# A change to a kernel

A Trainium2 kernel in raw Bass. Each change is traced through the code before it is run; then its result is given, and at the end why.

## The inputs

The reference program's inputs, by name, type and shape:

~~~text
x: float32 [6250, 256]
src: int32 [100000]
dst: int32 [100000]
L0_gnn_W_self: float32 [256, 256]
L0_gnn_W_neigh: float32 [256, 256]
L0_gnn_b: float32 [256]
L0_ffn_gamma: float32 [256]
L0_ffn_beta: float32 [256]
L0_ffn_Wr: float32 [256, 8]
L0_ffn_br: float32 [8]
L0_ffn_W1: float32 [8, 256, 512]
L0_ffn_b1: float32 [8, 512]
L0_ffn_W2: float32 [8, 512, 256]
L0_ffn_b2: float32 [8, 256]
~~~

## The kernel

This version passes the check below. Parts that the changes do not touch are left out, as marked.

~~~python
from contextlib import ExitStack
import concourse.bass as bass
from concourse import mybir
P = 128
F32 = mybir.dt.float32
I32 = mybir.dt.int32
ALU = mybir.AluOpType
ACT = mybir.ActivationFunctionType
AX = mybir.AxisListType
EPS = 1e-5
GT = 4
GS = 4
LC = 7
XS = 3
LOWEST = -3.0e38
def build(nc, x, src, dst, w_self, w_neigh, b_gnn, gamma, beta, w_r, b_r, w1, b1, w2, b2, out):
    NP, D = x.shape
    NB = NP // P
    NT = src.shape[1]
    NG = NT // GT
    NI = NG // GS
    DK = D // P
    NE, _, H = w1.shape
    HK = H // P
    R = D + 2
    NJ = (2 * NP + NE * (P - 1)) // P
    LC_N = NB // LC
    assert NB % LC == 0 and NG % GS == 0 and NI == NB and NJ % XS == 0 and NB * NE <= 512
    table = nc.dram_tensor("feature_table", [NP, D], F32, kind="Internal").ap()
    slots = nc.dram_tensor("slot_rows", [NJ * P, R], F32, kind="Internal").ap()
    with ExitStack() as ctx:
        def sb(name, shape, dt=F32):
            return ctx.enter_context(nc.sbuf_tensor(name, shape, dt))
        def sem(name):
            return ctx.enter_context(nc.semaphore(name))
        bank = [ctx.enter_context(nc.psum_tensor(f"bank{i}", [P, 512], F32)) for i in range(8)]
        res = sb("res", [P, NB, D])
        w2_sb = res[:, :, :].rearrange("p b d -> p (b d)")[:, 0:HK * NE * D].rearrange("p (k e d) -> p k e d", k=HK, e=NE)
        WF = max(NB * D, NE * DK * H + NE * H)
        feat_region = sb("feat_region", [P, WF])
        feat = feat_region[:, 0:NB * D].rearrange("p (b d) -> p b d", d=D)
        w1_sb = feat_region[:, 0:NE * DK * H].rearrange("p (k e h) -> p k e h", k=DK, e=NE)
        b1_sb = feat_region[:, NE * DK * H:NE * DK * H + NE * H].rearrange("p (e h) -> p e h", e=NE)
        agg = sb("agg", [P, NB + 1, R])
        ring = sb("ring", [P, GS * GT, R])
        pool_a = ring[:, :, :].rearrange("p a r -> p (a r)")
        onehot = sb("onehot", [P, GS, GT, P])
        onehot_flat = onehot[:, :, :, :].rearrange("p a b c -> p (a b c)")
        ws_sb = sb("ws_sb", [P, DK, D])
        wn_sb = sb("wn_sb", [P, DK, D])
        bg_sb = sb("bg_sb", [1, D])
        wr_sb = sb("wr_sb", [P, DK, NE])
        br_sb = sb("br_sb", [P, NE])
        gb_sb = sb("gb_sb", [P, 2, DK])
        ident = sb("ident", [P, P])
        upper = sb("upper", [P, P])
        ones = sb("ones", [P, P])
        zrow = sb("zrow", [P, 1, R])
# ... lines 59 to 62 left out
        idx = sb("idx", [P, GS, GT], I32)
        dst_i = sb("dst_i", [P, NT], I32)
        inside = sb("inside", [P, NT])
# ... lines 66 to 70 left out
        base_f = in_first[0:1, :]
        in_second = sb("in_second", [P, NG])
        n_missed = sb("n_missed", [P, 2])
        missed_i = sb("missed_i", [1, 1], I32)
        stats = sb("stats", [P, NB, 6])
# ... lines 76 to 83 stand in the diff
        def be(t, n):
            return t[:, n * BE:(n + 1) * BE].rearrange("p (b e) -> p b e", e=NE)
        edge_f = target
        logits, choice1 = be(inside, 0), be(inside, 1)
        choice2, work = be(target, 0), be(target, 1)
        both, total = be(missed, 0), be(missed, 1)
        incl = sb("incl", [P, NB, NE])
# ... lines 91 to 98 left out
        tiles_i = sb("tiles_i", [P, NE], I32)
        tiles_f = sb("tiles_f", [P, NE])
        tiles_c = sb("tiles_c", [P, NE])
        offset = sb("offset", [P, NE])
        reach = onehot_flat[0:1, 0:NJ * NE].rearrange("p (j e) -> p j e", e=NE)
# ... lines 104 to 118 stand in the diff
        x_in = [sem(f"x_in{c}") for c in range(LC_N)]
        w2_in = sem("w2_in")
        w1_in = sem("w1_in")
        b2_in = sem("b2_in")
# ... lines 123 to 138 left out
        gathered = [sem(f"gathered{q}") for q in range(GS)]
        hot_ready = sem("hot_ready")
        summed = [sem(f"summed{q}") for q in range(GS)]
        added = [sem(f"added{q}") for q in range(GS)]
        f_staged = sem("f_staged")
        f_turned = sem("f_turned")
        f_copied = sem("f_copied")
        f_product = sem("f_product")
        res_added = sem("res_added")
        m_idx = sem("m_idx")
        m_gathered = sem("m_gathered")
        m_hot = sem("m_hot")
# ... lines 151 to 170 stand in the diff
        plan_ready = sem("plan_ready")
# ... lines 172 to 187 stand in the diff
        gate_pe = sem("gate_pe")
        gate_act = sem("gate_act")
        block = ctx.enter_context(nc.Block())
        def rows(t):
            return t.rearrange("(b p) d -> p b d", p=P)
        x_v, table_v, out_v = rows(x), rows(table), rows(out[0:NP, :])
        slots_v = slots.rearrange("(j p) r -> j p r", p=P)
        @block.sync
        def _(sp):
            sp.dma_start(dst_i[:, :], dst).then_inc(dst_in, 16)
            for c in range(LC_N):
                s = slice(c * LC, (c + 1) * LC)
                sp.dma_start(res[:, s, :], x_v[:, s, :]).then_inc(x_in[c], 16)
            sp.dma_start(src_sb[:, :], src).then_inc(src_in, 16)
            sp.dma_start(ws_sb[:, :, :], w_self.rearrange("(k p) n -> p k n", p=P)).then_inc(small_in, 16)
            sp.dma_start(wn_sb[:, :, :], w_neigh.rearrange("(k p) n -> p k n", p=P)).then_inc(small_in, 16)
            sp.dma_start(bg_sb[:, :], b_gnn).then_inc(small_in, 16)
            sp.dma_start(wr_sb[:, :, :], w_r.rearrange("(k p) n -> p k n", p=P)).then_inc(small_in, 16)
            sp.dma_start(br_sb[:, :], b_r.broadcast_to([P, NE])).then_inc(small_in, 16)
            sp.dma_start(gb_sb[:, 0, :], gamma).then_inc(small_in, 16)
            sp.dma_start(gb_sb[:, 1, :], beta).then_inc(small_in, 16)
            for c in range(LC_N):
                s = slice(c * LC, (c + 1) * LC)
                sp.wait_ge(feat_ready, (c + 1) * LC)
                sp.dma_start(table_v[:, s, :], feat[:, s, :]).then_inc(table_out, 16)
            sp.wait_ge(zeroed, 3)
            NZ = NJ // 7
            for c in range(7):
                sp.dma_start(slots.rearrange("(c j p) r -> c p j r", p=P, c=7)[c],
                             zrow[:, :, :].broadcast_to([P, NZ, R])).then_inc(slots_zero, 16)
            sp.wait_ge(f_staged, NB)
            sp.wait_ge(table_out, 16 * LC_N)
            for k in range(DK):
                sp.dma_start(w1_sb[:, k, :, :], w1[:, k * P:(k + 1) * P, :].rearrange("e p h -> p e h")).then_inc(w1_in, 16)
            sp.dma_start(b1_sb, b1.broadcast_to([P, NE * H]).rearrange("p (e h) -> p e h", e=NE)).then_inc(w1_in, 16)
            sp.wait_ge(deg_ready, 1)
            sp.dma_start(b2_sb, b2.broadcast_to([P, NE * D]).rearrange("p (e d) -> p e d", e=NE)).then_inc(b2_in, 16)
            sp.dma_start(out[NP:NP + P, :], zrow[:, 0, 0:D]).then_inc(x1_out, 16)
            sp.wait_ge(st1_ready, NB + 1)
            for c in range(LC_N):
                s = slice(c * LC, (c + 1) * LC)
                sp.dma_start(out_v[:, s, :], res[:, s, :]).then_inc(x1_out, 16)
            sp.wait_ge(z_ready, NB)
            sp.wait_ge(x1_out, 16 * (LC_N + 1))
# ... lines 232 to 241 stand in the diff
            pool.memset(ones[:, :], 1.0).then_inc(consts, 1)
            pool.iota(iota[:, :], [[1, P]], base=0, channel_multiplier=0, allow_small_or_imprecise_dtypes=True).then_inc(consts, 1)
            pool.iota(iota_p[:, :], [[0, 1]], base=0, channel_multiplier=1, allow_small_or_imprecise_dtypes=True).then_inc(consts, 1)
            pool.iota(node_no[:, :], [[P, NB]], base=0, channel_multiplier=1, allow_small_or_imprecise_dtypes=True).then_inc(consts, 1)
            pool.iota(iota_j[:, :], [[1, NJ]], base=0, channel_multiplier=0, allow_small_or_imprecise_dtypes=True).then_inc(consts, 1)
            pool.wait_ge(consts, 1)
            pool.affine_select(out=ident[:, :], in_=ones[:, :], compare_op=ALU.is_equal, fill=0.0,
# ... lines 249 to 252 left out
            pool.iota(zrow[:, 0, D + 1:R], [[0, 1]], base=NP, channel_multiplier=1, allow_small_or_imprecise_dtypes=True).then_inc(zeroed, 1)
            pool.memset(ring[:, :, D:D + 1], 1.0).then_inc(ring_ones, 1)
            pool.memset(agg[:, :, :], 0.0).then_inc(agg_zero, 1)
            pool.wait_ge(agg_zero, 1)
            pool.sem_inc(zeroed, 1)
            pool.wait_ge(table_out, 16 * LC_N)
# ... lines 259 to 265 stand in the diff
                                                bass.IndirectOffsetOnAxis(idx[:, q, t:t + 1], 0)).then_inc(gathered[q], 16)
# ... lines 267 to 282 stand in the diff
                if k == 1:
                    pool.wait_ge(p2_set, 1)
                for b in range(NB):
# ... lines 286 to 303 stand in the diff
                for b in range(c * LC, (c + 1) * LC):
                    act.activation(feat[:, b, :], res[:, b, :], ACT.Identity, bias=nmr[:, b:b + 1],
                                   scale=rstd[:, b:b + 1]).then_inc(feat_ready, 1)
            act.wait_ge(feat_ready, NB)
# ... lines 308 to 330 stand in the diff
                act.activation(agg[:, bass.ds(b, 1), 0:D], res[:, bass.ds(b, 1), :], ACT.Identity,
# ... lines 332 to 361 stand in the diff
            pe.wait_ge(miss_sum, 1)
# ... lines 363 to 390 stand in the diff
            with pe.If(n_miss > 0):
                with pe.Fori(0, NT) as t:
                    pe.wait_ge(m_gathered, 16 * (t + 1))
# ... lines 394 to 420 stand in the diff
            pe.wait_ge(plan_ready, 1)
# ... lines 422 to 453 stand in the diff
                ins.then_inc(chain, 1)
                dve.wait_ge(chain, links[0])
            def scale_and_shift(lo, hi, n):
                dve.tensor_scalar(rstd[:, lo:hi], mv[:, lo:hi, 1], EPS, None, ALU.add).then_inc(var_ready, 1)
                dve.wait_ge(root_ready, n)
                link(dve.reciprocal(rstd[:, lo:hi], rstd[:, lo:hi]))
                return dve.scalar_tensor_tensor(out=nmr[:, lo:hi], in0=mv[:, lo:hi, 0], scalar=-1.0,
                                                in1=rstd[:, lo:hi], op0=ALU.mult, op1=ALU.mult)
            dve.wait_ge(dst_in, 16)
            dve.tensor_copy(base_f, dst_i[0:1, :].rearrange("p (g t) -> p g t", t=GT)[:, :, 0]).then_inc(base_ready, 1)
            for c in range(LC_N):
                dve.wait_ge(x_in[c], 16)
                for b in range(c * LC, (c + 1) * LC):
                    last = dve.bn_stats(stats[:, b, :], res[:, b, :])
                link(last)
                for b in range(c * LC, (c + 1) * LC):
                    last = dve.bn_aggr(mv[:, b, :], stats[:, b, :])
                link(last)
# ... lines 472 to 474 left out
            link(dve.tensor_copy(base_i[:, :], bank[6][:, 0:NG]))
            by_group = inside[:, :].rearrange("p (g t) -> p g t", t=GT)
            link(dve.tensor_tensor(by_group, dst_i[:, :].rearrange("p (g t) -> p g t", t=GT),
                                   base_i[:, :].unsqueeze(2).broadcast_to([P, NG, GT]), ALU.subtract))
            link(dve.tensor_scalar(missed[:, :], inside[:, :], 0.0, None, ALU.is_ge))
            link(dve.tensor_scalar(target[:, :], inside[:, :], float(P), None, ALU.is_lt))
            link(dve.tensor_tensor(inside[:, :], missed[:, :], target[:, :], ALU.mult))
            link(dve.tensor_scalar(target[:, :], inside[:, :], -1.0, 1.0, ALU.mult, ALU.add))
            link(dve.tensor_reduce(n_missed[:, 0:1], target[:, :], AX.X, ALU.add))
            dve.sem_inc(miss_sum, 1)
            link(dve.scalar_tensor_tensor(out=missed[:, :], in0=dst_i[:, :], scalar=1.0, in1=target[:, :],
                                          op0=ALU.add, op1=ALU.mult))
            link(dve.tensor_scalar(missed[:, :], missed[:, :], -1.0, None, ALU.add))
            link(dve.tensor_scalar(dst_i[:, :], dst_i[:, :], P - 1, None, ALU.bitwise_and))
            link(dve.scalar_tensor_tensor(out=target[:, :], in0=dst_i[:, :], scalar=1.0, in1=inside[:, :],
                                          op0=ALU.add, op1=ALU.mult))
            link(dve.tensor_scalar(target[:, :], target[:, :], -1.0, None, ALU.add))
            link(dve.tensor_scalar(block_i[:, :], base_i[0:1, :], 7, None, ALU.arith_shift_right))
            link(dve.tensor_scalar(base_i[:, :], base_i[:, :], P - 1, None, ALU.bitwise_and))
            link(dve.tensor_scalar(in_second[:, :], base_i[:, :], iota_p[:, 0:1], None, ALU.is_gt))
            link(dve.tensor_scalar(in_first[:, :], in_second[:, :], -1.0, 1.0, ALU.mult, ALU.add))
            dve.wait_ge(miss_bc, 1)
# ... lines 497 to 514 stand in the diff
                                                    in1=a, op0=ALU.mult, op1=ALU.add)
                last.then_inc(added[q], 1)
            with dve.Fori(0, NI) as i:
                one_hots(i, 0)
                for q in range(GS):
# ... lines 520 to 552 stand in the diff
            link(last)
            scale_and_shift(0, NB, LC_N + 1).then_inc(st1_ready, 1)
            with dve.Fori(0, NB) as b:
                dve.wait_ge(z_ready, b + 1)
                dve.bn_stats(stats[:, bass.ds(b, 1), :].rearrange("p o d -> p (o d)"),
                             agg[:, bass.ds(b, 1), 0:D].rearrange("p o d -> p (o d)")).then_inc(st2_ready, 1)
            dve.wait_ge(st2_ready, NB)
            for b in range(NB):
# ... lines 561 to 570 stand in the diff
            def choose(values, top, choice):
                link(dve.tensor_reduce(top, values, AX.X, ALU.max))
                link(dve.tensor_tensor(choice, values, over_e(top), ALU.is_lt))
                link(dve.scalar_tensor_tensor(out=choice, in0=choice, scalar=float(NE), in1=iota_e, op0=ALU.mult, op1=ALU.add))
# ... lines 575 to 577 left out
            link(dve.tensor_scalar(work, choice1, -1.0, 1.0, ALU.mult, ALU.add))
            link(dve.tensor_tensor(work, work, logits, ALU.mult))
            link(dve.scalar_tensor_tensor(out=work, in0=choice1, scalar=LOWEST, in1=work, op0=ALU.mult, op1=ALU.add))
            choose(work, v2[:, :], choice2)
            link(dve.tensor_tensor(both, choice1, choice2, ALU.add))
            dve.tensor_tensor(v2[:, :], v2[:, :], v1, ALU.subtract).then_inc(chosen, 1)
            dve.wait_ge(chosen, 2)
            dve.tensor_scalar(v1, p2[:, :], 1.0, None, ALU.add).then_inc(chosen, 1)
            dve.wait_ge(chosen, 3)
            link(dve.reciprocal(p1[:, :], v1))
            link(dve.tensor_tensor(p2[:, :], p2[:, :], p1[:, :], ALU.mult))
            dve.wait_ge(counted, 2)
            link(dve.tensor_copy(total, bank[7][:, 0:BE].rearrange("p (b e) -> p b e", e=NE)))
            ones_b = ones[:, 0:NB]
            for e in range(NE):
                last = dve.tensor_tensor_scan(incl[:, :, e], ones_b, total[:, :, e], 0.0, ALU.mult, ALU.add)
            link(last)
            link(dve.tensor_scalar(tiles_i[:, :], incl[:, NB - 1, :], float(P - 1), None, ALU.add))
            link(dve.tensor_scalar(tiles_i[:, :], tiles_i[:, :], 7, None, ALU.arith_shift_right))
            link(dve.tensor_copy(tiles_f[:, :], tiles_i[:, :]))
            link(dve.tensor_tensor_scan(tiles_c[:, :], ones[:, 0:NE], tiles_f[:, :], 0.0, ALU.mult, ALU.add))
            link(dve.tensor_tensor(offset[:, :], tiles_c[:, :], tiles_f[:, :], ALU.subtract))
            link(dve.tensor_tensor(work, incl[:, :, :], total, ALU.subtract))
            link(dve.tensor_tensor(work, work, bank[6][:, 0:BE].rearrange("p (b e) -> p b e", e=NE), ALU.add))
            link(dve.scalar_tensor_tensor(out=work, in0=offset[:, :].unsqueeze(1).broadcast_to([P, NB, NE]), scalar=float(P),
                                          in1=work, op0=ALU.mult, op1=ALU.add))
            for k, choice in ((0, choice1), (1, choice2)):
                link(dve.tensor_tensor(total, choice, work, ALU.mult))
                link(dve.tensor_reduce(slot_f[:, k, :], total, AX.X, ALU.add))
            link(dve.tensor_copy(slot_i[:, :, :], slot_f))
            link(dve.tensor_tensor(reach, iota_j[:, :].unsqueeze(2).broadcast_to([1, NJ, NE]),
                                   tiles_c[0:1, :].unsqueeze(1).broadcast_to([1, NJ, NE]), ALU.is_ge))
            link(dve.tensor_reduce(expert_f, reach, AX.X, ALU.add))
            link(dve.tensor_scalar(expert_i[:, :], expert_f, float(NE - 1), None, ALU.min))
            dve.wait_ge(xn_ready, NB)
            link(dve.tensor_copy(agg[:, 0:NB, D + 1], node_no[:, :]))
            dve.tensor_copy(agg[:, 0:NB, D], p1[:, :]).then_inc(plan_ready, 1)
            dve.wait_ge(scattered, 16 * NB)
# ... lines 616 to 642 stand in the diff
    import concourse.bacc as bacc
    from concourse.bass_utils import run_bass_kernel_spmd
    n, d = x.shape
    lc = LC * P
    n_pad = -(-n // lc) * lc
    e_pad = -(-len(src) // (P * GT * GS)) * (P * GT * GS)
# ... lines 649 to 669 left out
    got = run_bass_kernel_spmd(nc, [feeds], core_ids=[0]).results[0]["out"]
    return got[:n]
~~~

## The check

Each version is built for the chip and then run in the instruction-level simulator with its race detector on. The run must end, and the outputs must be finite and agree with the reference within bounds. A version can fail by a data race, a semaphore race, a deadlock, NaN or inf, wrong values, a read of memory that it has not written, or a refusal by the build. The simulator fills memory that was never written with NaN and refuses most reads of bytes that still belong to an earlier tile.

## Change 1, to the kernel above

~~~diff
--- before.py
+++ after.py
@@ -76,8 +76,9 @@
         mv = sb("mv", [P, NB, 2])
         rstd = sb("rstd", [P, NB])
         nmr = sb("nmr", [P, NB])
-        stage = sb("stage", [P, D])
-        stage_t = sb("stage_t", [P, DK, P])
+        stage = [sb("stage", [P, D]), onehot_flat[:, 2 * D:3 * D]]
+        stage_t = [onehot_flat[:, s * D:(s + 1) * D].rearrange("p (k t) -> p k t", k=DK) for s in range(2)]
+        stage_f = sb("stage_f", [P, DK, P])
         expert_i = sb("expert_i", [1, NJ], I32)
         BE = NB * NE
         assert 2 * BE <= NT
@@ -104,15 +105,14 @@
         iota_j = sb("iota_j", [1, NJ])
         expert_f = in_first[0:1, 0:NJ]
         b2_sb = pool_a[:, 0:NE * D].rearrange("p (e d) -> p e d", e=NE)
-        a0 = NE * D
-        hid = pool_a[:, a0:a0 + 2 * H].rearrange("p (s h) -> p s h", s=2)
-        assert a0 + 2 * H <= GS * GT * R
         row = [agg[:, s, :] for s in range(XS)]
+        y_out = [agg[:, XS + s, 0:D] for s in range(XS)]
+        xt = [agg[:, 2 * XS + s, 0:D].rearrange("p (k t) -> p k t", k=DK) for s in range(XS)]
+        row_tail = [sb(f"row_tail{s}", [P, R - D]) for s in range(XS)]
         row_id = [sb(f"row_id{s}", [P, 1], I32) for s in range(XS)]
-        y_out = [agg[:, XS + s, 0:D] for s in range(XS)]
-        xt = [onehot_flat[:, s * D:(s + 1) * D].rearrange("p (k t) -> p k t", k=DK) for s in range(2)]
-        ht = [onehot_flat[:, 2 * D + s * H:2 * D + (s + 1) * H].rearrange("p (k t) -> p k t", k=HK) for s in range(1)]
-        hid2 = [hid[:, s, :] for s in range(2)]
+        hid = pool_a[:, NE * D:NE * D + H]
+        ht = pool_a[:, NE * D + H:NE * D + 2 * H].rearrange("p (k t) -> p k t", k=HK)
+        assert NE * D + 2 * H <= GS * GT * R and 3 * XS <= NB
         small_in = sem("small_in")
         dst_in = sem("dst_in")
         src_in = sem("src_in")
@@ -151,20 +151,20 @@
         m_sum = sem("m_sum")
         m_add = sem("m_add")
         deg_ready = sem("deg_ready")
-        n_staged = sem("n_staged")
-        n_turned = sem("n_turned")
-        n_copied = sem("n_copied")
-        n_product = sem("n_product")
-        x1_ready = sem("x1_ready")
+        n_staged = [sem(f"n_staged{s}") for s in range(2)]
+        n_turned = [sem(f"n_turned{s}") for s in range(2)]
+        n_copied = [sem(f"n_copied{s}") for s in range(2)]
+        n_product = [sem(f"n_product{s}") for s in range(2)]
+        x1_ready = [sem(f"x1_ready{s}") for s in range(2)]
         st1_ready = sem("st1_ready")
         z_ready = sem("z_ready")
         st2_ready = sem("st2_ready")
         xn_ready = sem("xn_ready")
-        r_staged = sem("r_staged")
-        r_turned = sem("r_turned")
-        r_copied = sem("r_copied")
-        r_product = sem("r_product")
-        logit_ready = sem("logit_ready")
+        r_staged = [sem(f"r_staged{s}") for s in range(2)]
+        r_turned = [sem(f"r_turned{s}") for s in range(2)]
+        r_copied = [sem(f"r_copied{s}") for s in range(2)]
+        r_product = [sem(f"r_product{s}") for s in range(2)]
+        logit_ready = [sem(f"logit_ready{s}") for s in range(2)]
         x1_out = sem("x1_out")
         chosen = sem("chosen")
         counted = sem("counted")
@@ -172,16 +172,18 @@
         scattered = sem("scattered")
         p2_set = sem("p2_set")
         row_in = [sem(f"row_in{s}") for s in range(XS)]
+        row_free = sem("row_free")
         t_done = sem("t_done")
         xt_ready = sem("xt_ready")
         h_done = sem("h_done")
-        hb_ready = sem("hb_ready")
+        h_biased = sem("h_biased")
         gelu_done = sem("gelu_done")
         gt_done = sem("gt_done")
         ht_ready = sem("ht_ready")
         y_done = sem("y_done")
-        y_ready = [sem(f"y_ready{s}") for s in range(XS)]
-        id_ready = sem("id_ready")
+        y_ready = sem("y_ready")
+        y_free = sem("y_free")
+        y_biased = sem("y_biased")
         y_added = sem("y_added")
         chain = sem("chain")
         gate = sem("gate")
@@ -232,10 +234,16 @@
             for k in range(HK):
                 sp.dma_start(w2_sb[:, k, :, :], w2[:, k * P:(k + 1) * P, :].rearrange("e p d -> p e d")).then_inc(w2_in, 16)
             sp.wait_ge(scattered, 2 * 16 * NB)
-            with sp.Fori(0, NJ // XS) as i:
+            def load_row(j, s):
+                sp.dma_start(row[s], slots_v[bass.ds(j, 1), :, :].rearrange("o p r -> (o p) r")).then_inc(row_in[s], 16)
+            for s in range(XS):
+                load_row(s, s)
+            with sp.Fori(1, NJ // XS) as i:
                 for s in range(XS):
-                    sp.wait_ge(y_added, 16 * XS * i)
-                    sp.dma_start(row[s], slots_v[bass.ds(i * XS + s, 1), :, :].rearrange("o p r -> (o p) r")).then_inc(row_in[s], 16)
+                    sp.wait_ge(row_free, XS * i + s - XS + 1)
+                    load_row(XS * i + s, s)
+            for s in range(XS):
+                sp.wait_ge(row_in[s], 16 * (NJ // XS))
             sp.wait_ge(y_added, 16 * NJ)
         @block.gpsimd
         def _(pool):
@@ -259,7 +267,7 @@
             with pool.Fori(0, NI) as i:
                 for q in range(GS):
                     pool.wait_ge(idx_ready, GS * i + q + 1)
-                    pool.wait_ge(summed[q], i)
+                    pool.wait_ge(summed[q], i + 1)
                     pool.sem_inc(gate, 1)
                     for t in range(GT):
                         pool.indirect_dma_start(ring[:, q * GT + t, 0:D], None, table,
@@ -267,16 +275,24 @@
             pool.wait_ge(miss_ready, 1)
             n_miss = pool.value_load(missed_i[0:1, 0:1], min_val=0, max_val=NT * P)
             for q in range(GS):
-                pool.wait_ge(summed[q], NI)
+                pool.wait_ge(summed[q], NI + 1)
             with pool.If(n_miss > 0):
                 with pool.Fori(0, NT) as t:
-                    pool.wait_ge(m_gathered, 16 * t)
+                    pool.wait_ge(m_sum, NB * t + 1)
                     pool.tensor_copy(idx[:, 0, 0:1], src_sb[:, bass.ds(t, 1)]).then_inc(m_idx, 1)
                     pool.wait_ge(m_idx, t + 1)
-                    pool.wait_ge(m_sum, NB * t)
                     pool.sem_inc(gate, 1)
                     pool.indirect_dma_start(ring[:, 0, 0:D], None, table,
                                             bass.IndirectOffsetOnAxis(idx[:, 0, 0:1], 0)).then_inc(m_gathered, 16)
+            def staged(b, n, s):
+                pool.wait_ge(xn_ready, b + 1)
+                pool.wait_ge(r_turned[s], n + 1)
+                pool.sem_inc(gate, 1)
+                pool.tensor_copy(stage[s][:, :], agg[:, bass.ds(b, 1), 0:D].rearrange("p o d -> p (o d)")).then_inc(r_staged[s], 1)
+            staged(0, 0, 0)
+            with pool.Fori(0, NB // 2) as i:
+                staged(2 * i + 1, i, 1)
+                staged(2 * i + 2, i + 1, 0)
             pool.wait_ge(plan_ready, 1)
             pool.wait_ge(slots_zero, 16 * 7)
             for k in range(2):
@@ -286,18 +302,29 @@
                     pool.indirect_dma_start(slots, bass.IndirectOffsetOnAxis(slot_i[:, k, b:b + 1], 0),
                                             agg[:, b, :], None).then_inc(scattered, 16)
             pool.wait_ge(x1_out, 16 * (LC_N + 1))
-            with pool.Fori(0, NJ // XS) as i:
+            def add_rows(j, s):
+                pool.wait_ge(y_ready, j + 1)
+                pool.sem_inc(gate, 1)
+                pool.indirect_dma_start(out, bass.IndirectOffsetOnAxis(row_id[s][:, :], 0),
+                                        y_out[s], None, compute_op=ALU.add).then_inc(y_added, 16)
+            def added_before(j):
+                pool.wait_ge(y_added, 16 * j)
+                pool.sem_inc(y_free, 1)
+            add_rows(0, 0)
+            for j in range(1, XS):
+                added_before(j)
+                add_rows(j, j)
+            with pool.Fori(1, NJ // XS) as i:
                 for s in range(XS):
-                    pool.wait_ge(y_ready[s], i + 1)
-                    pool.wait_ge(y_added, 16 * (i * XS + s))
-                    pool.sem_inc(gate, 1)
-                    pool.indirect_dma_start(out, bass.IndirectOffsetOnAxis(row_id[s][:, :], 0),
-                                            y_out[s], None, compute_op=ALU.add).then_inc(y_added, 16)
+                    added_before(XS * i + s)
+                    add_rows(XS * i + s, s)
         @block.scalar
         def _(act):
             def root(lo, hi, n):
                 act.wait_ge(var_ready, n)
                 act.activation(rstd[:, lo:hi], rstd[:, lo:hi], ACT.Sqrt).then_inc(root_ready, 1)
+            for s in (f_copied, *n_copied):
+                act.sem_inc(s, 1)
             for c in range(LC_N):
                 root(c * LC, (c + 1) * LC, c + 1)
                 act.wait_ge(stats_ready, c + 1)
@@ -308,23 +335,31 @@
             act.wait_ge(src_in, 16)
             with act.Fori(0, NI) as i:
                 for q in range(GS):
-                    act.wait_ge(gathered[q], 16 * GT * i)
+                    act.wait_ge(summed[q], i + 1)
                     act.copy(idx[:, q, :], src_sb[:, bass.ds(i * GS * GT + q * GT, GT)]).then_inc(idx_ready, 1)
                     if q == 0:
-                        act.wait_ge(f_turned, i)
-                        act.copy(stage[:, :], feat[:, bass.ds(i, 1), :]).then_inc(f_staged, 1)
+                        act.wait_ge(f_turned, i + 1)
+                        act.copy(stage[0][:, :], feat[:, bass.ds(i, 1), :]).then_inc(f_staged, 1)
                     if q == 1:
-                        act.wait_ge(f_turned, i + 1)
-                        act.wait_ge(f_product, i)
-                        act.copy(stage_t[:, :, :], bank[4][:, 0:D].rearrange("p (k t) -> p k t", k=DK)).then_inc(f_copied, 1)
+                        act.wait_ge(f_turned, i + 2)
+                        act.wait_ge(f_product, i + 1)
+                        act.copy(stage_f[:, :, :], bank[4][:, 0:D].rearrange("p (k t) -> p k t", k=DK)).then_inc(f_copied, 1)
             act.wait_ge(deg_ready, 1)
-            act.wait_ge(f_product, NB)
-            with act.Fori(0, NB) as b:
-                act.wait_ge(n_turned, b)
-                act.activation(stage[:, :], agg[:, bass.ds(b, 1), 0:D], ACT.Copy, scale=rstd[:, bass.ds(b, 1)]).then_inc(n_staged, 1)
-                act.wait_ge(n_turned, b + 1)
-                act.wait_ge(n_product, b)
-                act.copy(stage_t[:, :, :], bank[4][:, 0:D].rearrange("p (k t) -> p k t", k=DK)).then_inc(n_copied, 1)
+            act.wait_ge(f_product, NB + 1)
+            def mean(b, n, s):
+                act.wait_ge(n_turned[s], n + 1)
+                act.activation(stage[s][:, :], agg[:, bass.ds(b, 1), 0:D], ACT.Copy, scale=rstd[:, bass.ds(b, 1)]).then_inc(n_staged[s], 1)
+            def mean_turned(n, s):
+                act.wait_ge(n_turned[s], n + 2)
+                act.wait_ge(n_product[s], n + 1)
+                act.copy(stage_t[s], bank[s][:, 0:D].rearrange("p (k t) -> p k t", k=DK)).then_inc(n_copied[s], 1)
+            mean(0, 0, 0)
+            with act.Fori(0, NB // 2) as i:
+                mean(2 * i + 1, i, 1)
+                mean_turned(i, 0)
+                mean(2 * i + 2, i + 1, 0)
+                mean_turned(i, 1)
+            mean_turned(NB // 2, 0)
             root(0, NB, LC_N + 1)
             act.wait_ge(st1_ready, NB + 1)
             with act.Fori(0, NB) as b:
@@ -332,30 +367,29 @@
                                bias=nmr[:, bass.ds(b, 1)], scale=rstd[:, bass.ds(b, 1)]).then_inc(z_ready, 1)
             root(0, NB, LC_N + 2)
             act.wait_ge(st2_ready, NB + 1)
-            act.wait_ge(z_ready, NB)
             with act.Fori(0, NB) as b:
-                act.activation(agg[:, bass.ds(b, 1), 0:D], agg[:, bass.ds(b, 1), 0:D], ACT.Identity,
-                               bias=nmr[:, bass.ds(b, 1)], scale=rstd[:, bass.ds(b, 1)]).then_inc(xn_ready, 1)
-                act.wait_ge(xn_ready, b + 1)
-                act.wait_ge(r_turned, b)
-                act.sem_inc(gate_act, 1)
-                act.activation(stage[:, :], agg[:, bass.ds(b, 1), 0:D], ACT.Copy).then_inc(r_staged, 1)
-                act.wait_ge(r_turned, b + 1)
-                act.wait_ge(r_product, b)
-                for k in range(DK):
-                    act.activation(stage_t[:, k, :], bank[4][:, k * P:(k + 1) * P], ACT.Identity,
-                                   bias=gb_sb[:, 1, k:k + 1], scale=gb_sb[:, 0, k:k + 1]).then_inc(r_copied, 1)
+                z = agg[:, bass.ds(b, 1), 0:D]
+                act.activation(z, z, ACT.Identity, bias=nmr[:, bass.ds(b, 1)], scale=rstd[:, bass.ds(b, 1)]).then_inc(xn_ready, 1)
             act.wait_ge(chosen, 1)
             act.activation(p2[:, :], v2[:, :], ACT.Exp).then_inc(chosen, 1)
             act.wait_ge(plan_ready, 1)
-            with act.Fori(0, NJ) as j:
-                act.wait_ge(hb_ready, j + 1)
-                act.activation(hid2[0], hid2[1], ACT.Gelu).then_inc(gelu_done, 1)
+            def gelu(j):
+                act.wait_ge(h_biased, j + 1)
+                act.activation(hid, hid, ACT.Gelu).then_inc(gelu_done, 1)
+            def hidden_turned(j):
                 act.wait_ge(gt_done, j + 1)
-                act.wait_ge(y_done, j)
-                act.copy(ht[0], bank[2][:, :].rearrange("p (k t) -> p k t", k=HK)).then_inc(ht_ready, 1)
+                if not isinstance(j, int) or j > 0:
+                    act.wait_ge(y_done, j)
+                act.copy(ht, bank[2][:, :].rearrange("p (k t) -> p k t", k=HK)).then_inc(ht_ready, 1)
+            gelu(0)
+            hidden_turned(0)
+            with act.Fori(1, NJ) as j:
+                gelu(j)
+                hidden_turned(j)
         @block.tensor
         def _(pe):
+            for s in (*summed, f_turned, f_product, m_sum, *n_turned, *n_product, *r_turned, *r_product):
+                pe.sem_inc(s, 1)
             pe.wait_ge(consts, 7)
             pe.wait_ge(base_ready, 1)
             pe.matmul(bank[6][:, 0:NG], ones[0:1, :], base_f, start=True, stop=True).then_inc(base_bc, 1)
@@ -363,28 +397,28 @@
             pe.matmul(bank[7][0:1, 0:1], n_missed[:, 0:1], ones[:, 0:1], start=True, stop=True).then_inc(miss_bc, 1)
             pe.wait_ge(small_in, 16 * 7)
             pe.wait_ge(ring_ones, 1)
-            def turn(n):
-                for k in range(n):
-                    last = pe.transpose(bank[4][:, k * P:(k + 1) * P], stage[:, k * P:(k + 1) * P], ident[:, :])
+            def turn(to, block):
+                for k in range(DK):
+                    last = pe.transpose(to[:, k * P:(k + 1) * P], block[:, k * P:(k + 1) * P], ident[:, :])
                 return last
             with pe.Fori(0, NI) as i:
                 for q in range(GS):
                     pe.wait_ge(hot_ready, GS * i + q + 1)
                     pe.wait_ge(gathered[q], 16 * GT * (i + 1))
-                    pe.wait_ge(added[q], i)
+                    pe.wait_ge(added[q], i + 1)
                     for t in range(GT):
                         last = pe.matmul(bank[q][:, 0:D + 1], onehot[:, q, t, :], ring[:, q * GT + t, 0:D + 1],
                                          start=(t == 0), stop=(t == GT - 1))
                     last.then_inc(summed[q], 1)
                     if q == 0:
                         pe.wait_ge(f_staged, i + 1)
-                        pe.wait_ge(f_copied, i)
-                        turn(DK).then_inc(f_turned, 1)
+                        pe.wait_ge(f_copied, i + 1)
+                        turn(bank[4], stage[0]).then_inc(f_turned, 1)
                     if q == 2:
-                        pe.wait_ge(f_copied, i + 1)
-                        pe.wait_ge(res_added, i)
+                        pe.wait_ge(f_copied, i + 2)
+                        pe.wait_ge(res_added, i + 1)
                         for k in range(DK):
-                            pe.matmul(bank[5][:, 0:D], stage_t[:, k, :], ws_sb[:, k, :], start=(k == 0), stop=False)
+                            pe.matmul(bank[5][:, 0:D], stage_f[:, k, :], ws_sb[:, k, :], start=(k == 0), stop=False)
                         pe.matmul(bank[5][:, 0:D], ones[0:1, :], bg_sb[:, :], start=False, stop=True).then_inc(f_product, 1)
             pe.wait_ge(miss_ready, 1)
             n_miss = pe.value_load(missed_i[0:1, 0:1], min_val=0, max_val=NT * P)
@@ -394,27 +428,29 @@
                     pe.sem_inc(gate_pe, 1)
                     with pe.Fori(0, NB) as w:
                         pe.wait_ge(m_hot, NB * t + w + 1)
-                        pe.wait_ge(m_add, NB * t + w)
+                        pe.wait_ge(m_add, NB * t + w + 1)
                         pe.matmul(bank[0][:, 0:D + 1], onehot[:, 0, 0, :], ring[:, 0, 0:D + 1],
                                   start=True, stop=True).then_inc(m_sum, 1)
-            with pe.Fori(0, NB) as b:
-                pe.wait_ge(n_staged, b + 1)
-                pe.wait_ge(n_copied, b)
-                turn(DK).then_inc(n_turned, 1)
-                pe.wait_ge(n_copied, b + 1)
-                pe.wait_ge(x1_ready, b)
+            def turn_block(n, s, staged, copied, turned):
+                pe.wait_ge(staged[s], n + 1)
+                pe.wait_ge(copied[s], n + 1)
+                turn(bank[s], stage[s]).then_inc(turned[s], 1)
+            def product(n, s, copied, used, weights, width, done):
+                pe.wait_ge(copied[s], n + 2)
+                pe.wait_ge(used[s], n + 1)
                 for k in range(DK):
-                    last = pe.matmul(bank[5][:, 0:D], stage_t[:, k, :], wn_sb[:, k, :], start=(k == 0), stop=(k == DK - 1))
-                last.then_inc(n_product, 1)
-            with pe.Fori(0, NB) as b:
-                pe.wait_ge(r_staged, b + 1)
-                pe.wait_ge(r_copied, DK * b)
-                turn(DK).then_inc(r_turned, 1)
-                pe.wait_ge(r_copied, DK * (b + 1))
-                pe.wait_ge(logit_ready, b)
-                for k in range(DK):
-                    last = pe.matmul(bank[5][:, 0:NE], stage_t[:, k, :], wr_sb[:, k, :], start=(k == 0), stop=(k == DK - 1))
-                last.then_inc(r_product, 1)
+                    last = pe.matmul(bank[2 + s][:, 0:width], stage_t[s][:, k, :], weights[:, k, :],
+                                     start=(k == 0), stop=(k == DK - 1))
+                last.then_inc(done[s], 1)
+            for turns, products in (((n_staged, n_copied, n_turned), (n_copied, x1_ready, wn_sb, D, n_product)),
+                                    ((r_staged, r_copied, r_turned), (r_copied, logit_ready, wr_sb, NE, r_product))):
+                turn_block(0, 0, *turns)
+                with pe.Fori(0, NB // 2) as i:
+                    turn_block(i, 1, *turns)
+                    product(i, 0, *products)
+                    turn_block(i + 1, 0, *turns)
+                    product(i, 1, *products)
+                product(NB // 2, 0, *products)
             pe.wait_ge(chosen, 3)
             pe.matmul(bank[6][:, 0:BE], upper[:, :], missed[:, 0:BE], start=True, stop=True).then_inc(counted, 1)
             pe.matmul(bank[7][:, 0:BE], ones[:, :], missed[:, 0:BE], start=True, stop=True).then_inc(counted, 1)
@@ -422,32 +458,61 @@
             pe.wait_ge(w1_in, 16 * (DK + 1))
             pe.wait_ge(w2_in, 16 * HK)
             pe.wait_ge(b2_in, 16)
-            with pe.Fori(0, NJ // XS) as i:
+            def expert_of(j):
+                return pe.value_load(expert_i[0:1, bass.ds(j, 1)], min_val=0, max_val=NE - 1)
+            def turn_rows(j, n, s):
+                pe.wait_ge(row_in[s], 16 * (n + 1))
+                if not isinstance(j, int) or j > 0:
+                    pe.wait_ge(xt_ready, j)
+                turn(bank[0], row[s]).then_inc(t_done, 1)
+            def hidden(j, s):
+                e = expert_of(j)
+                pe.wait_ge(xt_ready, j + 1)
+                if not isinstance(j, int) or j > 0:
+                    pe.wait_ge(h_biased, j)
+                for k in range(DK):
+                    last = pe.matmul(bank[1][:, :], xt[s][:, k, :], w1_sb[:, k, bass.ds(e, 1), :], start=(k == 0), stop=(k == DK - 1))
+                last.then_inc(h_done, 1)
+            def turn_hidden(j):
+                pe.wait_ge(gelu_done, j + 1)
+                if not isinstance(j, int) or j > 0:
+                    pe.wait_ge(ht_ready, j)
+                for k in range(HK):
+                    last = pe.transpose(bank[2][:, k * P:(k + 1) * P], hid[:, k * P:(k + 1) * P], ident[:, :])
+                last.then_inc(gt_done, 1)
+            def results(j):
+                e = expert_of(j)
+                pe.wait_ge(ht_ready, j + 1)
+                if not isinstance(j, int) or j > 0:
+                    pe.wait_ge(y_biased, j)
+                for k in range(HK):
+                    last = pe.matmul(bank[3][:, 0:D], ht[:, k, :], w2_sb[:, k, bass.ds(e, 1), :], start=(k == 0), stop=(k == HK - 1))
+                last.then_inc(y_done, 1)
+            def pe_step(j, n, s, peeled=False):
+                turn_hidden(j - 1)
+                s1 = (s + 1) % XS
+                turn_rows(j + 1, n + (s + 1) // XS, s1)
+                hidden(j, s)
+                results(j - 1)
+            turn_rows(0, 0, 0)
+            turn_rows(1, 0, 1)
+            hidden(0, 0)
+            for j in (1, 2):
+                pe_step(j, 0, j)
+            with pe.Fori(1, NJ // XS - 1) as i:
                 for s in range(XS):
-                    j = i * XS + s
-                    e = pe.value_load(expert_i[0:1, bass.ds(j, 1)], min_val=0, max_val=NE - 1)
-                    pe.wait_ge(row_in[s], 16 * (i + 1))
-                    pe.wait_ge(xt_ready, DK * j)
-                    for k in range(DK):
-                        last = pe.transpose(bank[0][:, k * P:(k + 1) * P], row[s][:, k * P:(k + 1) * P], ident[:, :])
-                    last.then_inc(t_done, 1)
-                    pe.wait_ge(xt_ready, DK * (j + 1))
-                    pe.wait_ge(hb_ready, j)
-                    for k in range(DK):
-                        last = pe.matmul(bank[1][:, :], xt[0][:, k, :], w1_sb[:, k, bass.ds(e, 1), :], start=(k == 0), stop=(k == DK - 1))
-                    last.then_inc(h_done, 1)
-                    pe.wait_ge(gelu_done, j + 1)
-                    pe.wait_ge(ht_ready, j)
-                    for k in range(HK):
-                        last = pe.transpose(bank[2][:, k * P:(k + 1) * P], hid2[0][:, k * P:(k + 1) * P], ident[:, :])
-                    last.then_inc(gt_done, 1)
-                    pe.wait_ge(ht_ready, j + 1)
-                    pe.wait_ge(id_ready, j)
-                    for k in range(HK):
-                        last = pe.matmul(bank[3][:, 0:D], ht[0][:, k, :], w2_sb[:, k, bass.ds(e, 1), :], start=(k == 0), stop=(k == HK - 1))
-                    last.then_inc(y_done, 1)
+                    pe_step(XS * i + s, i, s)
+            for j in range(NJ - XS, NJ - 1):
+                pe_step(j, j // XS, j % XS)
+            turn_hidden(NJ - 2)
+            hidden(NJ - 1, (NJ - 1) % XS)
+            results(NJ - 2)
+            turn_hidden(NJ - 1)
+            results(NJ - 1)
         @block.vector
         def _(dve):
+            for s in (*added, res_added, m_add, *x1_ready, *logit_ready, *r_copied):
+                dve.sem_inc(s, 1)
             links = [0]
             def link(ins):
                 links[0] += 1
@@ -497,18 +562,18 @@
             dve.tensor_copy(missed_i[:, :], bank[7][0:1, 0:1]).then_inc(miss_ready, 1)
             dve.wait_ge(agg_zero, 1)
             def one_hots(i, q):
-                dve.wait_ge(summed[q], i)
+                dve.wait_ge(summed[q], i + 1)
                 dve.tensor_tensor(onehot[:, q, :, :], iota[:, :].unsqueeze(1).broadcast_to([P, GT, P]),
                                   target[:, bass.ds(i * GS * GT + q * GT, GT)].unsqueeze(2).broadcast_to([P, GT, P]),
                                   ALU.is_equal).then_inc(hot_ready, 1)
             def add_sums(i, q):
                 g = i * GS + q
                 blk = dve.value_load(block_i[0:1, bass.ds(g, 1)], min_val=0, max_val=NB - 1)
-                dve.wait_ge(summed[q], i + 1)
+                dve.wait_ge(summed[q], i + 2)
                 if q:
-                    dve.wait_ge(added[q - 1], i + 1)
+                    dve.wait_ge(added[q - 1], i + 2)
                 else:
-                    dve.wait_ge(added[GS - 1], i)
+                    dve.wait_ge(added[GS - 1], i + 1)
                 for n, mask in ((0, in_first), (1, in_second)):
                     a = agg[:, bass.ds(blk + n, 1), 0:D + 1].rearrange("p o d -> p (o d)")
                     last = dve.scalar_tensor_tensor(out=a, in0=bank[q][:, 0:D + 1], scalar=mask[:, bass.ds(g, 1)],
@@ -520,33 +585,37 @@
                     if q + 1 < GS:
                         one_hots(i, q + 1)
                     add_sums(i, q)
-                dve.wait_ge(f_product, i + 1)
+                dve.wait_ge(f_product, i + 2)
                 r = res[:, bass.ds(i, 1), :].rearrange("p o d -> p (o d)")
                 dve.tensor_tensor(r, r, bank[5][:, 0:D], ALU.add).then_inc(res_added, 1)
             n_miss = dve.value_load(missed_i[0:1, 0:1], min_val=0, max_val=NT * P)
-            dve.wait_ge(added[GS - 1], NI)
+            dve.wait_ge(added[GS - 1], NI + 1)
             with dve.If(n_miss > 0):
                 with dve.Fori(0, NT) as t:
                     with dve.Fori(0, NB) as w:
-                        dve.wait_ge(m_sum, NB * t + w)
+                        dve.wait_ge(m_sum, NB * t + w + 1)
                         dve.tensor_scalar(onehot[:, 0, 0, :], iota[:, :], missed[:, bass.ds(t, 1)], None,
                                           ALU.is_equal).then_inc(m_hot, 1)
                         dve.wait_ge(m_hot, NB * t + w + 1)
                         m = missed[:, bass.ds(t, 1)]
                         dve.tensor_scalar(m, m, float(-P), None, ALU.add)
-                        dve.wait_ge(m_sum, NB * t + w + 1)
+                        dve.wait_ge(m_sum, NB * t + w + 2)
                         a = agg[:, bass.ds(w, 1), 0:D + 1].rearrange("p o d -> p (o d)")
                         dve.tensor_tensor(a, a, bank[0][:, 0:D + 1], ALU.add).then_inc(m_add, 1)
-                        dve.wait_ge(m_add, NB * t + w + 1)
+                        dve.wait_ge(m_add, NB * t + w + 2)
             link(dve.tensor_scalar(nmr[:, :], agg[:, 0:NB, D], 1.0, None, ALU.max))
             dve.reciprocal(rstd[:, :], nmr[:, :]).then_inc(deg_ready, 1)
-            dve.wait_ge(res_added, NB)
-            with dve.Fori(0, NB) as b:
-                dve.wait_ge(n_product, b + 1)
+            dve.wait_ge(res_added, NB + 1)
+            def x1_block(b, n, s):
+                dve.wait_ge(n_product[s], n + 2)
                 r = res[:, bass.ds(b, 1), :].rearrange("p o d -> p (o d)")
-                dve.tensor_tensor(r, r, bank[5][:, 0:D], ALU.add).then_inc(x1_ready, 1)
-                dve.wait_ge(x1_ready, b + 1)
+                dve.tensor_tensor(r, r, bank[2 + s][:, 0:D], ALU.add).then_inc(x1_ready[s], 1)
+                dve.wait_ge(x1_ready[s], n + 2)
                 dve.bn_stats(stats[:, bass.ds(b, 1), :].rearrange("p o d -> p (o d)"), r).then_inc(st1_ready, 1)
+            with dve.Fori(0, NB // 2) as i:
+                x1_block(2 * i, i, 0)
+                x1_block(2 * i + 1, i, 1)
+            x1_block(NB - 1, NB // 2, 0)
             dve.wait_ge(st1_ready, NB)
             for b in range(NB):
                 last = dve.bn_aggr(mv[:, b, :], stats[:, b, :])
@@ -561,10 +630,26 @@
                 last = dve.bn_aggr(mv[:, b, :], stats[:, b, :])
             link(last)
             scale_and_shift(0, NB, LC_N + 2).then_inc(st2_ready, 1)
-            with dve.Fori(0, NB) as b:
-                dve.wait_ge(r_product, b + 1)
-                dve.tensor_tensor(inside[:, bass.ds(b * NE, NE)], bank[5][:, 0:NE], br_sb[:, :], ALU.add).then_inc(logit_ready, 1)
-            dve.wait_ge(logit_ready, NB)
+            def turned(n, s):
+                dve.wait_ge(r_turned[s], n + 2)
+                dve.wait_ge(r_product[s], n + 1)
+                for k in range(DK):
+                    last = dve.tensor_scalar(stage_t[s][:, k, :], bank[s][:, k * P:(k + 1) * P], gb_sb[:, 0, k:k + 1],
+                                             gb_sb[:, 1, k:k + 1], ALU.mult, ALU.add)
+                last.then_inc(r_copied[s], 1)
+            def logit_block(b, n, s):
+                dve.wait_ge(r_product[s], n + 2)
+                dve.tensor_tensor(inside[:, bass.ds(b * NE, NE)], bank[2 + s][:, 0:NE], br_sb[:, :],
+                                  ALU.add).then_inc(logit_ready[s], 1)
+            turned(0, 0)
+            with dve.Fori(0, NB // 2) as i:
+                turned(i, 1)
+                logit_block(2 * i, i, 0)
+                turned(i + 1, 0)
+                logit_block(2 * i + 1, i, 1)
+            logit_block(NB - 1, NB // 2, 0)
+            dve.wait_ge(logit_ready[0], NB // 2 + 2)
+            dve.wait_ge(logit_ready[1], NB // 2 + 1)
             def over_e(t):
                 return t.unsqueeze(2).broadcast_to([P, NB, NE])
             iota_e = iota[:, 0:NE].unsqueeze(1).broadcast_to([P, NB, NE])
@@ -616,27 +701,53 @@
             dve.tensor_copy(agg[:, 0:NB, D], p2[:, :]).then_inc(p2_set, 1)
             dve.wait_ge(w1_in, 16 * (DK + 1))
             dve.wait_ge(b2_in, 16)
-            with dve.Fori(0, NJ // XS) as i:
+            def expert_of(j):
+                return dve.value_load(expert_i[0:1, bass.ds(j, 1)], min_val=0, max_val=NE - 1)
+            def rows_turned(j, s):
+                dve.wait_ge(t_done, j + 1)
+                for k in range(DK):
+                    last = dve.tensor_scalar(xt[s][:, k, :], bank[0][:, k * P:(k + 1) * P], gb_sb[:, 0, k:k + 1],
+                                             gb_sb[:, 1, k:k + 1], ALU.mult, ALU.add)
+                last.then_inc(xt_ready, 1)
+                if not isinstance(j, int) or j >= XS:
+                    dve.wait_ge(y_ready, j - XS + 1)
+                dve.tensor_copy(row_tail[s][:, :], row[s][:, D:R]).then_inc(row_free, 1)
+            def hidden_bias(j):
+                e = expert_of(j)
+                dve.wait_ge(h_done, j + 1)
+                if not isinstance(j, int) or j > 0:
+                    dve.wait_ge(gt_done, j)
+                dve.tensor_tensor(hid, bank[1][:, :], b1_sb[:, bass.ds(e, 1), :].rearrange("p o h -> p (o h)"),
+                                  ALU.add).then_inc(h_biased, 1)
+            def weighted(j, s):
+                e = expert_of(j)
+                dve.wait_ge(y_done, j + 1)
+                if not isinstance(j, int) or j >= XS:
+                    dve.wait_ge(y_free, j - XS + 1)
+                dve.tensor_copy(row_id[s][:, :], row_tail[s][:, 1:2])
+                dve.tensor_tensor(y_out[s], bank[3][:, 0:D], b2_sb[:, bass.ds(e, 1), :].rearrange("p o d -> p (o d)"),
+                                  ALU.add).then_inc(y_biased, 1)
+                dve.wait_ge(y_biased, j + 1)
+                dve.tensor_scalar(y_out[s], y_out[s], row_tail[s][:, 0:1], None, ALU.mult).then_inc(y_ready, 1)
+            def dve_step(j, s):
+                rows_turned(j + 1, (s + 1) % XS)
+                hidden_bias(j)
+                weighted(j - 1, (s - 1) % XS)
+            rows_turned(0, 0)
+            rows_turned(1, 1)
+            hidden_bias(0)
+            for j in range(1, XS + 1):
+                dve_step(j, j % XS)
+            for j in range(XS + 1, 2 * XS):
+                dve_step(j, j % XS)
+            with dve.Fori(2, NJ // XS - 1) as i:
                 for s in range(XS):
-                    j = i * XS + s
-                    e = dve.value_load(expert_i[0:1, bass.ds(j, 1)], min_val=0, max_val=NE - 1)
-                    dve.wait_ge(t_done, j + 1)
-                    dve.wait_ge(h_done, j)
-                    for k in range(DK):
-                        dve.tensor_scalar(xt[0][:, k, :], bank[0][:, k * P:(k + 1) * P], gb_sb[:, 0, k:k + 1],
-                                          gb_sb[:, 1, k:k + 1], ALU.mult, ALU.add).then_inc(xt_ready, 1)
-                    dve.wait_ge(h_done, j + 1)
-                    dve.wait_ge(gelu_done, j)
-                    dve.tensor_tensor(hid2[1], bank[1][:, :], b1_sb[:, bass.ds(e, 1), :].rearrange("p o h -> p (o h)"),
-                                      ALU.add).then_inc(hb_ready, 1)
-                    dve.wait_ge(y_done, j + 1)
-                    dve.wait_ge(y_added, 16 * XS * i)
-                    dve.tensor_copy(row_id[s][:, :], row[s][:, D + 1:D + 2])
-                    y = y_out[s]
-                    dve.tensor_tensor(y, bank[3][:, 0:D], b2_sb[:, bass.ds(e, 1), :].rearrange("p o d -> p (o d)"),
-                                      ALU.add).then_inc(id_ready, 1)
-                    dve.wait_ge(id_ready, j + 1)
-                    dve.tensor_scalar(y, y, row[s][:, D:D + 1], None, ALU.mult).then_inc(y_ready[s], 1)
+                    dve_step(XS * i + s, s)
+            for j in range(NJ - XS, NJ - 1):
+                dve_step(j, j % XS)
+            hidden_bias(NJ - 1)
+            weighted(NJ - 2, (NJ - 2) % XS)
+            weighted(NJ - 1, (NJ - 1) % XS)
 def kernel(x, src, dst, L0_gnn_W_self, L0_gnn_W_neigh, L0_gnn_b, L0_ffn_gamma, L0_ffn_beta, L0_ffn_Wr, L0_ffn_br,
            L0_ffn_W1, L0_ffn_b1, L0_ffn_W2, L0_ffn_b2):
     import numpy as np
~~~

### Trace

1. Hunks, in order.
- Buffers: `stage` becomes a pair, with `stage[1]` and both `stage_t` inside `onehot_flat`. `stage_f` is new. `xt` moves to `agg[:, 6..8]`, `y_out` stays at `agg[:, 3..5]`, `hid` and `ht` take `ring` space after `b2_sb`, and `row_tail` is added.
- Semaphores: pairs for the n, r, x1 and logit steps; `row_free`, `h_biased`, `y_free`, `y_biased`; one `y_ready`.
- SP: row loads are gated by `row_free`. Pool: waits on pre-incremented counters, a new `staged` copy, and a serial `add_rows`.
- ACT: `idx` reuse waits on `summed`; `mean`/`mean_turned`; a split gelu. PE and DVE: pre-increments, two-slot phases on banks 0-3, and a skewed expert pipeline.

2. Sizes. `bank[1][:, :]` makes H 512. The printed assertions and rearranges fit NE=8, D=256, NB=49: NJ = 2·49+7 = 105, divisible by 7 and by 3; w2 takes 8192 of 12544 floats. NB=7 breaks `3 * XS <= NB`; NB=28 gives `res` 7168 floats, too few for w2 at D=256. The `NB // 2` loops need NB odd, and 49 is odd: `2 * i + 2` ends at 48. `onehot_flat` has 2048 columns and 768 are used. In `ring`, 2048+1024 = 3072 fits in 4128. SBUF growth is three tiny tails.

3. Pre-increments. Which counters gained one, and did every wait follow? `summed`: `one_hots` i+1, `add_sums` i+2, Pool i+1 and NI+1, ACT i+1. `added`: PE i+1, DVE i+2, i+1 and NI+1. `f_turned`, `f_copied`, `f_product` and `res_added` all moved by one, including `f_product, NB + 1`. `f_staged` has no pre-increment and SP still waits NB. `m_sum` and `m_add` moved as well. Each pre-increment comes from the engine that makes the later ones, so no second engine mixes into a count.

4. Does the changed `idx` wait protect the gather's reads? ACT at trip i waits `summed[q], i + 1`, the sum of trip i-1, which PE issued after `gathered[q], 16 * GT * i`. The indices were consumed. No cycle through this wait: the trip-i sum needs idx of trip i, whose own wait asks only for the previous sum. In the miss loop `m_sum, NB * t + 1` covers trip t-1, whose matmuls followed `m_gathered, 16 * t`, so dropping that wait costs nothing.

5. n phase. `stage[1]` and `stage_t` overlay `onehot`. ACT first writes them after `deg_ready`, which DVE raises after the last `added` and after the miss loop, so PE's one-hot reads have ended. Trips:
- `mean(0,0,0)` passes `n_turned[0]` >= 1; PE turns into bank 0, making it 2.
- `mean_turned(0,0)` waits 2 and `n_product[0]` >= 1, then makes `n_copied[0]` 2.
- `product(0,0)` waits 2 and `x1_ready[0]` >= 1 and writes bank 2; `x1_block` waits `n_product[0]` >= 2.
Middle, i=10, slot 0: the turn waits `n_copied[0]` >= 12, i.e. the copy of n=10 is done. Last: `mean_turned(24,0)` waits 26 against 1+25 turns. Banks 0-1 are PE/ACT and 2-3 PE/DVE, each use guarded both ways.

6. Router phase. Removing `act.wait_ge(z_ready, NB)`: is the in-place write of `agg` ordered behind the z writes and stats reads? DVE waits `z_ready` up to NB before `st2_ready` reaches NB+1, which ACT waits for. Ordered.
Pool's `staged` waits `xn_ready, b + 1` and `r_turned[s], n + 1`; its operands are SBUF only, which GpSimd may touch. DVE `turned` waits `r_turned[s], n + 2` and `r_product[s], n + 1`, so bank s is full and `stage_t[s]` free. PE's next turn in that bank waits `r_copied[s], n + 1`, the previous copy. At the end `logit_ready[0]` is 1+25 = 26 = NB//2+2, and `[1]` is 1+24 = 25. `reach` overwrites `onehot_flat` only after those waits, hence after the products. `tensor_scalar` with two fp32 pointer scalars and one PSUM input is legal.

7. Expert buffers. First writers of `agg` slots: DVE itself waited only `scattered, 16 * NB`, which looks short for `xt` at `agg[:, 6]`. But the first `xt` write follows `t_done`, PE follows `row_in`, and SP issued that load after `scattered, 2 * 16 * NB`. Closed. `hid` follows all gathers and lies beside `b2_sb`.

8. Expert trips.
- PE: rows 0 and 1, hidden 0, steps 1-2, loop 3..101, steps 102-103, tail 104.
- DVE: rows 0 and 1, bias 0, steps 1-5, loop 6..101, steps 102-103, tail. Rows, biases and results are each made 105 times.
Step 3: `turn_hidden(2)` waits `gelu_done` 3, available from `hidden_bias(2)` in DVE step 2. `turn_rows(4)` waits `xt_ready` 4. `hidden(3)` waits `h_biased` 3. `results(2)` waits `ht_ready` 3 and `y_biased` 2. ACT's `hidden_turned(2)` needs `gt_done` 3 and `y_done` 2, from PE step 2. DVE step 3 needs `t_done` 5, `h_done` 4, `gt_done` 3 and `y_done` 3, all of PE step 3 in the same order. No cycle.
Reuse: `xt[1]` for row 4 was read by `hidden(1)`, issued on PE before `turn_rows(4)`; the Trainium skill's TensorE page says matmuls complete in program order, so `t_done` covers it.

9. `row_tail` is written by DVE in `rows_turned(j)` and read by DVE in `weighted(j)`. The skill's VectorE page warns that the DRAIN after every DVE op does not make same-engine read-after-write safe. Which wait stands between? `hidden_bias(j)` follows the tail copy, and its `h_biased` feeds gelu, the turn, and then `results(j)`; `weighted(j)` waits `y_done, j + 1`. With VectorE a strict FIFO, as that skill's TensorE page says, the tail copy is complete by then. Overwriting the tail waits `y_ready, j - XS + 1`. The `row_id` copy precedes the op that raises `y_ready`.

10. Rows: SP for j=3 waits `row_free` 1, raised after row 0's last read; for j=104 it waits 102. Outputs: `weighted(3)` waits `y_free` 1, raised after `y_added` 16; `weighted(104)` waits 102 and Pool raises 104. Each accumulate waits for every earlier one in full, as the DMA page demands. SP ends on 16·105.

11. Register use: peeled steps add about twenty `value_load`s each on PE and DVE. The Trainium skill does not give a register limit, so this stays a small open risk. The line that incremented `gate_act` is gone and no printed wait uses it.

12. Weighing: no printed wait disagrees with its count, and no buffer reuse is left open. The riskiest new access is DVE's read of `row_tail` in `weighted`, closed by `dve.wait_ge(y_done, j + 1)` through `h_biased`. The forecast is that the version passes; the residue is build limits on the peeled code.

Verdict before the run: it passes the check (chance of passing: 84 in 100).

### Result

The version passed the check.

## Why change 1 passed

A near version failed with a data race:

~~~text
RaceCondition: Single-core race (core 0)
WRITE(row_tail0) without proper synchronization with prior op READ(row_tail0) which is DVE instruction #1234, but this WRITE is only synchronized with DVE instructions through #1233.
Prior Instruction I-2715 : DVE TensorScalarPtr wait:S[y_biased]>=1 out=[dt.float32@agg_set+774:[[12900, 128], [1, 256]]] in=[dt.float32@agg_set+774:[[12900, 128], [1, 256]], dt.float32@row_tail0_set:[[2, 128], [1, 1]]] op0=AluOpType.mult reverse0=False op1=AluOpType.bypass reverse1=False apply_transpose=False is_tensor_scalar_addr=False is_scalar_tensor_tensor=False is_tensor_tensor_scan=False negate_second_output=False  update:S[y_ready]++1
[cut]
~~~

From that version to this one:

~~~diff
--- before.py
+++ after.py
@@ -710,4 +710,6 @@
                                              gb_sb[:, 1, k:k + 1], ALU.mult, ALU.add)
                 last.then_inc(xt_ready, 1)
+                if not isinstance(j, int) or j >= XS:
+                    dve.wait_ge(y_ready, j - XS + 1)
                 dve.tensor_copy(row_tail[s][:, :], row[s][:, D:R]).then_inc(row_free, 1)
             def hidden_bias(j):
~~~

The weak place is the reuse of `row_tail[s]` three rows later. `weighted(0)`, in `dve_step(1)`, ends with a `tensor_scalar` that reads `row_tail[s][:, 0:1]` and raises `y_ready`. `rows_turned(3)`, in `dve_step(2)`, then copies a new tail into the same buffer.

Both are DVE instructions, but the message shows that the checker does not count issue order as order. The earlier waits do not cover this read: `t_done` 4 depends on `xt_ready` 3 and on a row load released by `row_free` 1, and both were raised before that read. DVE's `y_biased` wait covers only the preceding add, likely the message's #1233.

This version adds `dve.wait_ge(y_ready, j - XS + 1)` before the copy. For j = 3 it waits for 1, the increment of that very read; for j = 104 it waits for 102.

The near version lacks those two lines. Its message names the prior READ of `row_tail0` as DVE #1234, with `wait:S[y_biased]>=1` and `update:S[y_ready]++1`, and says that the WRITE is synchronized only through #1233. The writer is not printed; it is likely the tail copy for j = 3. The rule that decides comes from the message. Whether a chip would go wrong there was not run.

The trace in hindsight. Step 9 decided it with "Overwriting the tail waits `y_ready, j - XS + 1`"; step 12 instead ranked the tail's read as riskiest. Its `y_done` wait covers that read, not the later overwrite.

Step 8: `gt_done` 3 is not "from PE step 2"; `turn_hidden(2)` runs in PE step 3. Nor does DVE wait "in the same order": PE raises `gt_done` 3 before `t_done` 5, while DVE waits for it third. No cycle results.

Step 11: "about twenty `value_load`s each" is wrong for PE: its peeled code has 12, DVE's 18. The pass settles that step's register doubt.

Step 2 inferred the sizes; the message's 12900 = 50·258 agrees with NB 49 and D 256.

To carry over. When a pipeline keeps a small per-slot copy, check that the overwrite waits for the slot's last reader to complete, on that reader's semaphore or by something later that covers it, even on the same engine. A wait on the instruction before that reader is one short.
